# How the bf16 attention mask and bf16 identity get on chip: fp32 constants staged in SBUF and cast by VectorE, with the matching semaphore counts

A Trainium2 kernel in raw Bass, reviewed for correctness before it was run.

## The reference

~~~python
import numpy as np
import jax
import jax.numpy as jnp
def _softmax(x, axis=-1):
    return jax.nn.softmax(x, axis=axis)
def _gelu(x):
    return jax.nn.gelu(x, approximate=True)
def _silu(x):
    return jax.nn.silu(x)
def _sigmoid(x):
    return jax.nn.sigmoid(x)
def _layernorm(x, axis=-1, eps=1e-05):
    m = jnp.mean(x, axis=axis, keepdims=True)
    v = jnp.var(x, axis=axis, keepdims=True)
    return (x - m) / jnp.sqrt(v + eps)
def _scatter_add(tgt, idx, src, axis=0):
    return tgt.at[idx].add(src)
def _segment_sum(src, seg, n):
    return jax.ops.segment_sum(src, seg, n)
kernel_name = 'mk_prb_d1_jaxref_r8_dc0188'
def setup_inputs(seed: int=0):
    np.random.seed(seed)
    _w = jnp.asarray
    def _L0_attn_setup():
        import jax, jax.numpy as jnp
        import numpy as np
        B, S, D = (4, 512, 128)
        H = 8
        DK = D // H
        DV = D // H
        KLEPE = 5
        ROPE_BASE = 10000.0
        def rotate_half(x):
            x1, x2 = jnp.split(x, 2, axis=-1)
            return jnp.concatenate([-x2, x1], axis=-1)
        def rope_sin_cos(seq_len, dim):
            inv_freq = 1.0 / ROPE_BASE ** (jnp.arange(0, dim, 2, dtype=jnp.float32) / dim)
            freqs = jnp.arange(seq_len, dtype=jnp.float32)[:, None] * inv_freq[None, :]
            emb = jnp.concatenate([freqs, freqs], axis=-1)
            return (jnp.sin(emb), jnp.cos(emb))
        def mala_attn(q, k, v):
            sin, cos = rope_sin_cos(q.shape[1], q.shape[-1])
            sin, cos = (sin[None, :, None, :], cos[None, :, None, :])
            q = q * cos + rotate_half(q) * sin
            k = k * cos + rotate_half(k) * sin
            scale = q.shape[-1] ** (-0.5)
            seq_len = q.shape[1]
            kv = jnp.einsum('bshd,bshe->bhde', k, v)
            ksum = k.sum(axis=1)
            vsum = v.sum(axis=1)
            num = jnp.einsum('bshd,bhde->bshe', q, kv) * scale + vsum[:, None, :, :]
            den = jnp.einsum('bshd,bhd->bsh', q, ksum) * scale + seq_len
            return num / den[..., None]
        def lepe_conv(v, w, b):
            Bb, Ss = (v.shape[0], v.shape[1])
            x = v.transpose(0, 2, 3, 1).reshape(Bb, H * DV, Ss)
            y = jax.lax.conv_general_dilated(x, w, window_strides=(1,), padding=[(KLEPE // 2, KLEPE // 2)], dimension_numbers=('NCH', 'OIH', 'NCH'), feature_group_count=H * DV)
            y = y + b[None, :, None]
            return y.reshape(Bb, H, DV, Ss).transpose(0, 3, 1, 2)
        key = jax.random.key(seed)
        ks = jax.random.split(key, 8)
        w = 0.02
        return {'hidden_states': jax.random.normal(ks[0], (B, S, D), dtype=jnp.float32), 'Wq': jax.random.normal(ks[1], (D, D), dtype=jnp.float32) * w, 'Wk': jax.random.normal(ks[2], (D, D), dtype=jnp.float32) * w, 'Wv': jax.random.normal(ks[3], (D, D), dtype=jnp.float32) * w, 'Wg': jax.random.normal(ks[4], (D, D), dtype=jnp.float32) * w, 'Wo': jax.random.normal(ks[5], (D, D), dtype=jnp.float32) * w, 'lepe_w': jax.random.normal(ks[6], (D, 1, KLEPE), dtype=jnp.float32) * 0.1, 'lepe_b': jnp.zeros((D,), dtype=jnp.float32)}
    _L0_attn_in = _L0_attn_setup()
    def _L0_ffn_setup():
        import jax, jax.numpy as jnp
        import numpy as np
        DIM = 128
        DEPTH = 6
        HEADS = 16
        DIM_HEAD = 64
        WINDOW = 32
        INNER = HEADS * DIM_HEAD
        DIM_INNER = int(DIM * 4 * 2 / 3)
        QK_SCALE = 8.0
        def shift_tokens(t):
            a, s = jnp.split(t, 2, -1)
            s = jnp.pad(s, ((0, 0), (1, 0), (0, 0)))[:, :-1]
            return jnp.concatenate([a, s], -1)
        def l2norm(t):
            return t / jnp.maximum(jnp.linalg.norm(t, axis=-1, keepdims=True), 1e-12)
        def rotate_half(x):
            x1, x2 = jnp.split(x, 2, -1)
            return jnp.concatenate([-x2, x1], -1)
        def rotary_tables(n):
            half = jnp.arange(0, DIM_HEAD, 2, dtype=jnp.float32)
            inv_freq = 1.0 / 10000.0 ** (half / DIM_HEAD)
            t = jnp.arange(n, dtype=jnp.float32)
            freqs = t[:, None] * inv_freq[None, :]
            freqs = jnp.concatenate([freqs, freqs], -1)
            base_scale = (half + 0.4 * DIM_HEAD) / (1.4 * DIM_HEAD)
            power = (t - n // 2) / (WINDOW // 2)
            scale = base_scale[None, :] ** power[:, None]
            scale = jnp.concatenate([scale, scale], -1)
            return (freqs, scale)
        def local_attention(q, k, v):
            b, h, n, d = q.shape
            w = WINDOW
            nw = n // w
            bq = q.reshape(b, h, nw, w, d)
            bk = k.reshape(b, h, nw, w, d)
            bv = v.reshape(b, h, nw, w, d)
            def look(t):
                p = jnp.pad(t, ((0, 0), (0, 0), (1, 0), (0, 0), (0, 0)))
                return jnp.concatenate([p[:, :, :nw], p[:, :, 1:]], axis=3)
            bk2, bv2 = (look(bk), look(bv))
            seq = jnp.arange(n).reshape(nw, w)
            seq_p = jnp.pad(seq, ((1, 0), (0, 0)), constant_values=-1)
            jt = jnp.concatenate([seq_p[:nw], seq_p[1:]], axis=1)
            it = seq[:, :, None]
            jb = jt[:, None, :]
            mask = (it < jb) | (it > jb + w) | (jb == -1)
            sim = jnp.einsum('bhwie,bhwje->bhwij', bq, bk2) * QK_SCALE
            sim = jnp.where(mask, -jnp.finfo(sim.dtype).max, sim)
            attn = jax.nn.softmax(sim, -1)
            out = jnp.einsum('bhwij,bhwje->bhwie', attn, bv2)
            return out.reshape(b, h, n, d)
        def attn_layer(x, Wqkv, qs, ksc, Wo):
            b, n, _ = x.shape
            qkv = x @ Wqkv
            q, k, v = jnp.split(qkv, 3, -1)
            sh = lambda t: t.reshape(b, n, HEADS, DIM_HEAD).transpose(0, 2, 1, 3)
            q, k, v = (sh(q), sh(k), sh(v))
            q = l2norm(q) * qs
            k = l2norm(k) * ksc
            freqs, scale = rotary_tables(n)
            cos, sin = (jnp.cos(freqs), jnp.sin(freqs))
            q = q * cos * scale + rotate_half(q) * sin * scale
            inv = 1.0 / scale
            k = k * cos * inv + rotate_half(k) * sin * inv
            out = local_attention(q, k, v)
            out = out.transpose(0, 2, 1, 3).reshape(b, n, INNER)
            return out @ Wo
        def ffn_layer(x, g, bln, W1, b1, W2, b2):
            mu = x.mean(-1, keepdims=True)
            var = ((x - mu) ** 2).mean(-1, keepdims=True)
            xn = (x - mu) / jnp.sqrt(var + 1e-05) * g + bln
            hg = xn @ W1 + b1
            a, gate = jnp.split(hg, 2, -1)
            return a * jax.nn.gelu(gate, approximate=False) @ W2 + b2
        key = jax.random.key(seed)
        ks = jax.random.split(key, 8)
        B, N = (2, 256)
        init = lambda k, shape: jax.random.normal(k, shape, jnp.float32) * 0.02
        return {'x': jax.random.normal(ks[0], (B, N, DIM), jnp.float32), 'Wqkv': init(ks[1], (DEPTH, DIM, 3 * INNER)), 'q_scale': jnp.ones((DEPTH, DIM_HEAD), jnp.float32), 'k_scale': jnp.ones((DEPTH, DIM_HEAD), jnp.float32), 'Wo': init(ks[2], (DEPTH, INNER, DIM)), 'ln_g': jnp.ones((DEPTH, DIM), jnp.float32), 'ln_b': jnp.zeros((DEPTH, DIM), jnp.float32), 'W1': init(ks[3], (DEPTH, DIM, 2 * DIM_INNER)), 'b1': jnp.zeros((DEPTH, 2 * DIM_INNER), jnp.float32), 'W2': init(ks[4], (DEPTH, DIM_INNER, DIM)), 'b2': jnp.zeros((DEPTH, DIM), jnp.float32)}
    _L0_ffn_in = _L0_ffn_setup()
    _d = {'L0_attn_hidden_states': _L0_attn_in['hidden_states'], 'L0_attn_Wq': _L0_attn_in['Wq'], 'L0_attn_Wk': _L0_attn_in['Wk'], 'L0_attn_Wv': _L0_attn_in['Wv'], 'L0_attn_Wg': _L0_attn_in['Wg'], 'L0_attn_Wo': _L0_attn_in['Wo'], 'L0_attn_lepe_w': _L0_attn_in['lepe_w'], 'L0_attn_lepe_b': _L0_attn_in['lepe_b'], 'L0_ffn_Wqkv': _L0_ffn_in['Wqkv'], 'L0_ffn_q_scale': _L0_ffn_in['q_scale'], 'L0_ffn_k_scale': _L0_ffn_in['k_scale'], 'L0_ffn_Wo': _L0_ffn_in['Wo'], 'L0_ffn_ln_g': _L0_ffn_in['ln_g'], 'L0_ffn_ln_b': _L0_ffn_in['ln_b'], 'L0_ffn_W1': _L0_ffn_in['W1'], 'L0_ffn_b1': _L0_ffn_in['b1'], 'L0_ffn_W2': _L0_ffn_in['W2'], 'L0_ffn_b2': _L0_ffn_in['b2']}
    _x0 = _d['L0_attn_hidden_states']
    _d['L0_attn_hidden_states'] = jax.random.normal(jax.random.fold_in(jax.random.key(seed), 1), (1, 2048, 128), dtype=_x0.dtype)
    del _x0
    return _d
def reference(L0_attn_hidden_states, L0_attn_Wq, L0_attn_Wk, L0_attn_Wv, L0_attn_Wg, L0_attn_Wo, L0_attn_lepe_w, L0_attn_lepe_b, L0_ffn_Wqkv, L0_ffn_q_scale, L0_ffn_k_scale, L0_ffn_Wo, L0_ffn_ln_g, L0_ffn_ln_b, L0_ffn_W1, L0_ffn_b1, L0_ffn_W2, L0_ffn_b2):
    def _L0_attn_ref(hidden_states, Wq, Wk, Wv, Wg, Wo, lepe_w, lepe_b):
        import jax, jax.numpy as jnp
        import numpy as np
        B, S, D = (4, 512, 128)
        H = 8
        DK = D // H
        DV = D // H
        KLEPE = 5
        ROPE_BASE = 10000.0
        def rotate_half(x):
            x1, x2 = jnp.split(x, 2, axis=-1)
            return jnp.concatenate([-x2, x1], axis=-1)
        def rope_sin_cos(seq_len, dim):
            inv_freq = 1.0 / ROPE_BASE ** (jnp.arange(0, dim, 2, dtype=jnp.float32) / dim)
            freqs = jnp.arange(seq_len, dtype=jnp.float32)[:, None] * inv_freq[None, :]
            emb = jnp.concatenate([freqs, freqs], axis=-1)
            return (jnp.sin(emb), jnp.cos(emb))
        def mala_attn(q, k, v):
            sin, cos = rope_sin_cos(q.shape[1], q.shape[-1])
            sin, cos = (sin[None, :, None, :], cos[None, :, None, :])
            q = q * cos + rotate_half(q) * sin
            k = k * cos + rotate_half(k) * sin
            scale = q.shape[-1] ** (-0.5)
            seq_len = q.shape[1]
            kv = jnp.einsum('bshd,bshe->bhde', k, v)
            ksum = k.sum(axis=1)
            vsum = v.sum(axis=1)
            num = jnp.einsum('bshd,bhde->bshe', q, kv) * scale + vsum[:, None, :, :]
            den = jnp.einsum('bshd,bhd->bsh', q, ksum) * scale + seq_len
            return num / den[..., None]
        def lepe_conv(v, w, b):
            Bb, Ss = (v.shape[0], v.shape[1])
            x = v.transpose(0, 2, 3, 1).reshape(Bb, H * DV, Ss)
            y = jax.lax.conv_general_dilated(x, w, window_strides=(1,), padding=[(KLEPE // 2, KLEPE // 2)], dimension_numbers=('NCH', 'OIH', 'NCH'), feature_group_count=H * DV)
            y = y + b[None, :, None]
            return y.reshape(Bb, H, DV, Ss).transpose(0, 3, 1, 2)
        Bb, Ss, _ = hidden_states.shape
        q = (hidden_states @ Wq.T).reshape(Bb, Ss, H, DK)
        k = (hidden_states @ Wk.T).reshape(Bb, Ss, H, DK)
        v = (hidden_states @ Wv.T).reshape(Bb, Ss, H, DV)
        o_gate = hidden_states @ Wg.T
        o = mala_attn(q, k, v) + lepe_conv(v, lepe_w, lepe_b)
        o = o.reshape(Bb, Ss, H * DV) * o_gate
        return o @ Wo.T
    def _L0_ffn_ref(x, Wqkv, q_scale, k_scale, Wo, ln_g, ln_b, W1, b1, W2, b2):
        import jax, jax.numpy as jnp
        import numpy as np
        DIM = 128
        DEPTH = 6
        HEADS = 16
        DIM_HEAD = 64
        WINDOW = 32
        INNER = HEADS * DIM_HEAD
        DIM_INNER = int(DIM * 4 * 2 / 3)
        QK_SCALE = 8.0
        def shift_tokens(t):
            a, s = jnp.split(t, 2, -1)
            s = jnp.pad(s, ((0, 0), (1, 0), (0, 0)))[:, :-1]
            return jnp.concatenate([a, s], -1)
        def l2norm(t):
            return t / jnp.maximum(jnp.linalg.norm(t, axis=-1, keepdims=True), 1e-12)
        def rotate_half(x):
            x1, x2 = jnp.split(x, 2, -1)
            return jnp.concatenate([-x2, x1], -1)
        def rotary_tables(n):
            half = jnp.arange(0, DIM_HEAD, 2, dtype=jnp.float32)
            inv_freq = 1.0 / 10000.0 ** (half / DIM_HEAD)
            t = jnp.arange(n, dtype=jnp.float32)
            freqs = t[:, None] * inv_freq[None, :]
            freqs = jnp.concatenate([freqs, freqs], -1)
            base_scale = (half + 0.4 * DIM_HEAD) / (1.4 * DIM_HEAD)
            power = (t - n // 2) / (WINDOW // 2)
            scale = base_scale[None, :] ** power[:, None]
            scale = jnp.concatenate([scale, scale], -1)
            return (freqs, scale)
        def local_attention(q, k, v):
            b, h, n, d = q.shape
            w = WINDOW
            nw = n // w
            bq = q.reshape(b, h, nw, w, d)
            bk = k.reshape(b, h, nw, w, d)
            bv = v.reshape(b, h, nw, w, d)
            def look(t):
                p = jnp.pad(t, ((0, 0), (0, 0), (1, 0), (0, 0), (0, 0)))
                return jnp.concatenate([p[:, :, :nw], p[:, :, 1:]], axis=3)
            bk2, bv2 = (look(bk), look(bv))
            seq = jnp.arange(n).reshape(nw, w)
            seq_p = jnp.pad(seq, ((1, 0), (0, 0)), constant_values=-1)
            jt = jnp.concatenate([seq_p[:nw], seq_p[1:]], axis=1)
            it = seq[:, :, None]
            jb = jt[:, None, :]
            mask = (it < jb) | (it > jb + w) | (jb == -1)
            sim = jnp.einsum('bhwie,bhwje->bhwij', bq, bk2) * QK_SCALE
            sim = jnp.where(mask, -jnp.finfo(sim.dtype).max, sim)
            attn = jax.nn.softmax(sim, -1)
            out = jnp.einsum('bhwij,bhwje->bhwie', attn, bv2)
            return out.reshape(b, h, n, d)
        def attn_layer(x, Wqkv, qs, ksc, Wo):
            b, n, _ = x.shape
            qkv = x @ Wqkv
            q, k, v = jnp.split(qkv, 3, -1)
            sh = lambda t: t.reshape(b, n, HEADS, DIM_HEAD).transpose(0, 2, 1, 3)
            q, k, v = (sh(q), sh(k), sh(v))
            q = l2norm(q) * qs
            k = l2norm(k) * ksc
            freqs, scale = rotary_tables(n)
            cos, sin = (jnp.cos(freqs), jnp.sin(freqs))
            q = q * cos * scale + rotate_half(q) * sin * scale
            inv = 1.0 / scale
            k = k * cos * inv + rotate_half(k) * sin * inv
            out = local_attention(q, k, v)
            out = out.transpose(0, 2, 1, 3).reshape(b, n, INNER)
            return out @ Wo
        def ffn_layer(x, g, bln, W1, b1, W2, b2):
            mu = x.mean(-1, keepdims=True)
            var = ((x - mu) ** 2).mean(-1, keepdims=True)
            xn = (x - mu) / jnp.sqrt(var + 1e-05) * g + bln
            hg = xn @ W1 + b1
            a, gate = jnp.split(hg, 2, -1)
            return a * jax.nn.gelu(gate, approximate=False) @ W2 + b2
        for i in range(DEPTH):
            x = attn_layer(shift_tokens(x), Wqkv[i], q_scale[i], k_scale[i], Wo[i]) + x
            x = ffn_layer(shift_tokens(x), ln_g[i], ln_b[i], W1[i], b1[i], W2[i], b2[i]) + x
        return x
    x = L0_attn_hidden_states
    xn = _layernorm(x, axis=-1)
    x = x + _L0_attn_ref(xn, L0_attn_Wq, L0_attn_Wk, L0_attn_Wv, L0_attn_Wg, L0_attn_Wo, L0_attn_lepe_w, L0_attn_lepe_b) + _L0_ffn_ref(xn, L0_ffn_Wqkv, L0_ffn_q_scale, L0_ffn_k_scale, L0_ffn_Wo, L0_ffn_ln_g, L0_ffn_ln_b, L0_ffn_W1, L0_ffn_b1, L0_ffn_W2, L0_ffn_b2)
    return x
_drawn_inputs = setup_inputs
def setup_inputs(seed=0):
    import zlib
    import numpy as np
    out = dict(_drawn_inputs(seed))
    spreads = {'L0_attn_lepe_b': (0.0, 0.8),
     'L0_ffn_q_scale': (1.0, 0.6),
     'L0_ffn_k_scale': (1.0, 0.6),
     'L0_ffn_ln_g': (1.0, 0.6),
     'L0_ffn_ln_b': (0.0, 0.8),
     'L0_ffn_b1': (0.0, 0.8),
     'L0_ffn_b2': (0.0, 0.1)}
    factors = {'L0_attn_Wq': 8.0,
     'L0_attn_Wk': 8.0,
     'L0_attn_Wv': 8.0,
     'L0_attn_Wg': 8.0,
     'L0_attn_Wo': 8.0,
     'L0_attn_lepe_w': 8.0,
     'L0_ffn_W1': 3.641,
     'L0_ffn_W2': 3.573}
    for name, (base, spread) in spreads.items():
        noise = np.random.default_rng([zlib.crc32(name.encode()), seed]).standard_normal(out[name].shape)
        drawn = base * np.exp(spread * noise) if base else spread * noise
        out[name] = jnp.asarray(drawn.astype(out[name].dtype))
    for name, factor in factors.items():
        out[name] = (out[name] * factor).astype(out[name].dtype)
    return out
~~~

## The kernel before

This version passed the check below.

Parts that the change does not touch are left out, as marked.

~~~python
from contextlib import ExitStack
import concourse.bass as bass
import numpy as np
from concourse import mybir
F32 = mybir.dt.float32
F32R = mybir.dt.float32r
BF16 = mybir.dt.bfloat16
ALU = mybir.AluOpType
ACT = mybir.ActivationFunctionType
AX = mybir.AxisListType
P = 128
S = 2048
D = 128
T = 512
G = S // T
C = T // P
NCH = S // P
W = 32
NW = P // W
DEPTH = 6
H = 16
DH = 64
HP = H // 2
INNER = H * DH
F = 341
FT = [(0, 128), (128, 128), (256, 85)]
KEYS = 2 * W
H1, DK = 8, 16
KLEPE = 5
NEG = -1e25
TINY = 1e-24
LN_EPS = 1e-5
QK_SCALE = 8.0
QS, QSR, KS, KSR, LG, LB, B1A, B1G, B2 = 0, 1, 2, 3, 4, 5, 6, 9, 12
NV = 13
WQ, WQR, WK, WKR, WV = 0, 1, 2, 3, 4
def constants():
    import ml_dtypes
    f32 = np.float32
    t = np.arange(S, dtype=f32)
    half = np.arange(0, DH, 2, dtype=f32)
    inv_freq = (f32(1.0) / f32(10000.0) ** (half / f32(DH))).astype(f32)
    freqs = (t[:, None] * inv_freq[None, :]).astype(f32)
    base = ((half + f32(0.4 * DH)) / f32(1.4 * DH)).astype(f32)
    scale = (base[None, :] ** ((t - S // 2) / (W // 2)).astype(f32)[:, None]).astype(f32)
    cos, sin = np.cos(freqs), np.sin(freqs)
    both = lambda a: np.concatenate([a, a], 1)
    sign = np.concatenate([-np.ones(DH // 2, f32), np.ones(DH // 2, f32)])[None, :]
    per_token = [both(cos * scale), both(sin * scale) * sign, both(cos / scale), both(sin / scale) * sign]
    rope = np.stack([np.concatenate([a.T, a.T], 0) for a in per_token], 1).astype(f32)
    rope = np.ascontiguousarray(rope.reshape(P, 4, G, T).transpose(2, 0, 1, 3))
    inv1 = (f32(1.0) / f32(10000.0) ** (np.arange(0, DK, 2, dtype=f32) / f32(DK))).astype(f32)
    fr1 = (t[:, None] * inv1[None, :]).astype(f32)
    c1, s1 = both(np.cos(fr1)), both(np.sin(fr1))
    s1[:, :DK // 2] *= -1
    rope1 = np.stack([c1, s1], 1).astype(f32).reshape(NCH, P, 2, DK).transpose(1, 0, 2, 3)
    a = np.arange(P) % W
    kk = np.arange(KEYS)
    seen = (kk[None, :] >= a[:, None]) & (kk[None, :] <= a[:, None] + W)
    first = seen & ~((np.arange(P)[:, None] < W) & (kk[None, :] < W))
    mask = np.where(np.stack([first] + [seen] * (G - 1), 1), 0.0, NEG)
    ind = np.zeros((P, HP, W), f32)
    sel = np.zeros((P, HP, P), f32)
    for j in range(HP):
        for h in range(2):
            ind[h * DH:(h + 1) * DH, j, 2 * (j // 4) + h] = 1
            sel[W * (j % 4) + 2 * (j // 4) + h, j, h * DH:(h + 1) * DH] = 1
    blk = (np.arange(P)[:, None] // DK == np.arange(P)[None, :] // DK).astype(f32)
    return {
        "c_rope": rope,
        "c_rope1": np.ascontiguousarray(rope1),
        "c_mask": mask.astype(ml_dtypes.bfloat16),
        "c_identb": np.eye(P, dtype=f32).astype(ml_dtypes.bfloat16),
        "c_ident": np.eye(P, dtype=f32),
        "c_ind": ind,
        "c_sel": sel,
        "c_blk": blk,
    }
def program(nc, a):
    with ExitStack() as ctx:
        def sb(name, shape, dt=F32):
            return ctx.enter_context(nc.sbuf_tensor(name, shape, dt))
        def sem(name):
            return ctx.enter_context(nc.semaphore(name))
        ps = ctx.enter_context(nc.psum_tensor("ps", [P, 8, 512], F32))
        XA = sb("XA", [P, S])
        XB = sb("XB", [P, T])
        CA = sb("CA", [P, G + 1])
        CB = sb("CB", [P, G + 1])
        rope = sb("rope", [P, 4, T])
        wh = sb("wh", [P, 5 * INNER], F32R)
        wl = sb("wl", [P, 5 * INNER], F32R)
        wo = sb("wo", [P, HP, D])
        w1h = sb("w1h", [P, 2 * F], F32R)
        w1l = sb("w1l", [P, 2 * F], F32R)
        w2 = sb("w2", [P, 3, D])
        vec = sb("vec", [P, NV])
        Kb = sb("Kb", [P, HP, W + T])
        Qb = sb("Qb", [P, HP, T])
        UV = sb("UV", [P, 2, 2, T])
        sq = sb("sq", [P, 4, T])
        xs = sb("xs", [P, T])
        xh = sb("xh", [P, T], F32R)
        xl = sb("xl", [P, T], F32R)
        Vs = sb("Vs", [P, C, 2, 512])
        V2 = sb("V2", [P, 4 * C + 1, 512])
        E = sb("E", [P, HP, 2, KEYS])
        Pr = sb("Pr", [P, HP, 2, KEYS])
        PT = sb("PT", [P, HP, P])
        On = sb("On", [P, HP, 2, DH])
        OT = sb("OT", [P, HP, P])
        R = sb("R", [P, T])
        Rh = sb("Rh", [P, T], F32R)
        Rl = sb("Rl", [P, T], F32R)
# ... lines 115 to 117 left out
        ri = sb("ri", [P, HP, 2])
        mask = sb("mask", [P, G, KEYS], BF16)
        identb = sb("identb", [P, P], BF16)
        ident = sb("ident", [P, P])
        ind = sb("ind", [P, HP, W])
        sel = sb("sel", [P, HP, P], F32R)
# ... lines 124 to 127 left out
        Prflat = Pr[:, :, :, :].rearrange("p j r k -> p (j r k)")
        Hh = [Eflat[:, 0:T], Eflat[:, T:2 * T], Prflat[:, 0:T]]
        Vflat = Vs[:, :, :, :].rearrange("p c h n -> p (c h n)")
        wraw = Vflat[:, 0:3 * INNER]
        w1raw = Vflat[:, 3 * INNER:3 * INNER + 2 * F]
        V2flat = V2[:, :, :].rearrange("p w n -> p (w n)")
        xt = V2flat[:, 0:S].rearrange("p (c n) -> p c n", c=NCH)
        xn = V2flat[:, S:2 * S].rearrange("p (c n) -> p c n", c=NCH)
        vT = V2flat[:, 2 * S:3 * S + KLEPE - 1]
        Qflat = Qb[:, :, :].rearrange("p j t -> p (j t)")
        qT = Qflat[:, 0:S]
        wb = Qflat[:, S:S + 5 * P]
        kvs = Qflat[:, S + 5 * P:S + 6 * P]
        ksb = Qflat[:, S + 6 * P:S + 7 * P]
        blk = Qflat[:, S + 7 * P:S + 8 * P]
        lw = Qflat[:, S + 8 * P:S + 8 * P + KLEPE + 1]
        ksum = Qflat[:, S + 8 * P + 8:S + 8 * P + 9]
        vsum = Qflat[:, S + 8 * P + 9:S + 8 * P + 10]
        rope1 = rope[:, 0, :].rearrange("p (c a n) -> p c a n", c=NCH, a=2)
        stats = Pr[:, 0:4, :, :].rearrange("p j r n -> p (j r n)")[:, 0:6 * NCH].rearrange("p (c n) -> p c n", c=NCH)
        mv = Pr[:, 4:8, :, :].rearrange("p j r n -> p (j r n)")[:, 0:2 * NCH].rearrange("p (c n) -> p c n", c=NCH)
        rstd1 = On[:, 0, 0, 0:NCH]
        def split(x):
            return x.rearrange("p (h s f) -> p h s f", s=2, f=DH // 2)
        raws = [split(wraw[:, i * INNER:(i + 1) * INNER]) for i in range(3)]
        weight_blocks = [(WK, raws[1]), (WKR, raws[1][:, :, ::-1, :]), (WV, raws[2]), (WQ, raws[0]),
                         (WQR, raws[0][:, :, ::-1, :])]
        SEMS = """const_in x_in b1_in scratch_out out_done
            bn_done mv_done rs1_done xn_done xT_done qkv1_done u1_done qk1_done v1_done kv_done kvs_done
            qTp_done qT_done vTp_done vT_done f1_done cv_done o1_done y1_done x1_done memset_done pool_set sel_done
            tab_in w_in wh_done wl_done vec_in xa_done xs_act xs_dve xh_done xl_done proj_done sq_done rope_mul rot_done
            norm_done rc_done ln_done r_done rhl_done rkb_done khat_done rqt_done rq_done vproj_done vs_done
            v2_slot v2_in k_halo s_done e_done m_done sub_done p_done rs_done ri_done pt_done pts_done o_done
            on_done ot_done ots_done wo_done xb_done z_act z_dve mu_done zc_done zsq_done var_done vare_done
            zln_done rstd_done zr_done zn_done zh_done zl_done h_done gelu_done hm_done w2_done
            fin_done fin_sum""".split()
        s = {name: sem(name) for name in SEMS}
        block = ctx.enter_context(nc.Block())
        @block.sync
        def _(e):
            e.dma_start(xt, a["x"].rearrange("(c p) n -> p c n", p=P)).then_inc(s["x_in"], 16)
            for dst, src in ((ident[:, :], a["c_ident"]), (identb[:, :], a["c_identb"]), (mask[:, :, :], a["c_mask"]),
                             (ind[:, :, :], a["c_ind"]), (Kb[:, :, 0:P], a["c_sel"])):
                e.dma_start(dst, src).then_inc(s["const_in"], 16)
            for i, name in enumerate(("Wq", "Wk", "Wv", "Wg", "Wo")):
                e.dma_start(wb[:, i * P:(i + 1) * P], a[name]).then_inc(s["b1_in"], 16)
            e.dma_start(blk, a["c_blk"]).then_inc(s["b1_in"], 16)
            e.dma_start(lw, a["lepe"]).then_inc(s["b1_in"], 16)
            e.dma_start(rope1, a["c_rope1"]).then_inc(s["b1_in"], 16)
            def layer_weights(l):
                e.dma_start(wraw, a["Wqkv"][bass.ds(l, 1)].rearrange("o p n -> p (o n)")).then_inc(s["w_in"], 16)
                e.dma_start(w1raw, a["W1"][bass.ds(l, 1)].rearrange("o p n -> p (o n)")).then_inc(s["w_in"], 16)
            layer_weights(0)
            e.wait_ge(s["x1_done"], G)
            e.dma_start(a["scratch"].rearrange("(c p) n -> p c n", p=P), xt).then_inc(s["scratch_out"], 16)
            e.wait_ge(s["scratch_out"], 16)
            with e.Fori(0, DEPTH) as l:
                e.wait_ge(s["xa_done"], l * G + G)
                e.dma_start(wo[:, :, :], a["Wo2"][bass.ds(l, 1)].rearrange("o p j n -> p (o j) n")).then_inc(s["vec_in"], 16)
                e.dma_start(w2[:, :, :], a["W2"][bass.ds(l, 1)].rearrange("o p j n -> p (o j) n")).then_inc(s["vec_in"], 16)
                e.dma_start(vec[:, :], a["vec"][bass.ds(l, 1)].rearrange("o p n -> p (o n)")).then_inc(s["vec_in"], 16)
                with e.Fori(0, G) as g:
                    n = l * G + g
                    e.wait_ge(s["xh_done"], n + 1)
                    e.dma_start(rope[:, :, :], a["c_rope"][bass.ds(g, 1)].rearrange("o p i t -> p (o i) t")).then_inc(s["tab_in"], 16)
                    e.wait_ge(s["vs_done"], n * C + C)
                    e.wait_ge(s["v2_slot"], n * 2 + 2)
                    for par in range(2):
                        for own in range(2):
                            for w in range(NW):
                                p0 = par * DH + own * W
                                first = w + 1 - own
                                e.dma_start(V2[p0:p0 + W, first:first + 4 * C - 3:4, :],
                                            Vs[w * W:(w + 1) * W, :, par, :]).then_inc(s["v2_in"], 16)
                e.wait_ge(s["v2_in"], (l * G + G) * 256)
                layer_weights(l + 1)
            e.wait_ge(s["xa_done"], (DEPTH + 1) * G)
            e.dma_start(xt, a["scratch"].rearrange("(c p) n -> p c n", p=P)).then_inc(s["scratch_out"], 16)
            out = a["out"].rearrange("(c p) n -> p c n", p=P)
            for g in range(G):
                e.wait_ge(s["fin_sum"], g + 1)
                e.dma_start(out[:, g * C:(g + 1) * C, :], xt[:, g * C:(g + 1) * C, :]).then_inc(s["out_done"], 16)
            e.wait_ge(s["out_done"], 16 * G)
            e.wait_ge(s["w_in"], 32 * (DEPTH + 1))
        @block.tensor
        def _(e):
            def mm(out, lhsT, rhs, start=True, stop=True, **kw):
                return e.matmul(out, lhsT, rhs, start=start, stop=stop, **kw)
            def mm3(out, hi, lo, mh, ml, start=True, stop=True):
                mm(out, hi, mh, start, False)
                mm(out, lo, mh, False, False)
                return mm(out, hi, ml, False, stop)
            e.wait_ge(s["const_in"], 80)
            e.wait_ge(s["memset_done"], 6)
            for g in range(G):
                for c in range(C):
                    e.wait_ge(s["xn_done"], g * C + c + 1)
                    ins = e.transpose(ps[:, g, c * P:(c + 1) * P], xn[:, g * C + c, :], ident[:, :])
                ins.then_inc(s["xT_done"], 1)
            e.wait_ge(s["b1_in"], 16 * 8)
            def kv_sums(c):
                e.wait_ge(s["qk1_done"], c + 1)
                e.wait_ge(s["v1_done"], c + 1)
                b = c % 2
                k_t = UV[:, b, 1, P:2 * P]
                v_t = sq[:, b, 0:P]
                mm(ps[:, 2, 0:P + 1], k_t, sq[:, b, 0:P + 1], c == 0, c == NCH - 1)
                mm(ps[:, 3, 0:1], v_t, sq[:, b, P:P + 1], c == 0, c == NCH - 1)
                if c >= 4 and c % 2 == 0:
                    e.wait_ge(s["qT_done"], c // 2 - 1)
                e.transpose(ps[:, 4 + (c // 2) % 2, (c % 2) * P:(c % 2 + 1) * P], UV[:, b, 1, 0:P],
                            ident[:, :]).then_inc(s["kv_done"], 1)
            e.wait_ge(s["xa_done"], G)
            for c in range(NCH):
                if c >= 2:
                    e.wait_ge(s["u1_done"], 3 * (c - 1))
                    e.wait_ge(s["v1_done"], c - 1)
                mm(ps[:, c % 2, 0:2 * P], XA[:, c * P:(c + 1) * P], wb[:, 0:2 * P])
                mm(ps[:, 6 + c % 2, 0:P], XA[:, c * P:(c + 1) * P], wb[:, 2 * P:3 * P]).then_inc(s["qkv1_done"], 1)
                if c >= 1:
                    kv_sums(c - 1)
            kv_sums(NCH - 1)
            e.wait_ge(s["u1_done"], 3 * NCH)
            e.wait_ge(s["v1_done"], NCH)
            for g in range(G):
                if g >= 2:
                    e.wait_ge(s["vT_done"], g - 1)
                mm(ps[:, g % 2, :], wb[:, 2 * P:3 * P], XA[:, g * T:(g + 1) * T]).then_inc(s["vTp_done"], 1)
            e.wait_ge(s["kvs_done"], 4)
            e.wait_ge(s["qT_done"], NCH // 2)
            for g in range(G):
                if g >= 1:
                    e.wait_ge(s["o1_done"], g)
                mm(ps[:, 4, :], wb[:, 3 * P:4 * P], XA[:, g * T:(g + 1) * T])
                mm(ps[:, 5, :], kvs, qT[:, g * T:(g + 1) * T])
                mm(ps[:, 6, :], ksb, qT[:, g * T:(g + 1) * T]).then_inc(s["f1_done"], 1)
                e.wait_ge(s["o1_done"], g + 1)
                if g >= 1:
                    e.wait_ge(s["x1_done"], g)
                for c in range(C):
                    ins = mm(ps[:, 7, c * P:(c + 1) * P], sq[:, 3, c * P:(c + 1) * P], wb[:, 4 * P:5 * P])
                ins.then_inc(s["y1_done"], 1)
            e.wait_ge(s["x1_done"], G)
            e.wait_ge(s["sel_done"], 1)
            with e.Fori(0, DEPTH) as l:
                with e.Fori(0, G) as g:
                    n = l * G + g
                    e.wait_ge(s["wh_done"], l * 6 + 6)
                    e.wait_ge(s["wl_done"], l * 6 + 6)
                    e.wait_ge(s["xh_done"], n + 1)
                    e.wait_ge(s["xl_done"], n + 1)
                    def qk_tile(t):
                        if t >= 2:
                            e.wait_ge(s["sq_done"], n * 16 + t - 1)
                            e.wait_ge(s["rope_mul"], n * 32 + 2 * (t - 1))
                        first = (WK if t < HP else WQ) * INNER + (t % HP) * P
                        for r in range(2):
                            c0 = first + r * INNER
                            ins = mm3(ps[:, 2 * (t % 2) + r, :], wh[:, c0:c0 + P], wl[:, c0:c0 + P], xh[:, :], xl[:, :])
                        ins.then_inc(s["proj_done"], 1)
                    def norms(q4):
                        e.wait_ge(s["sq_done"], n * 16 + 4 * q4 + 4)
                        if q4 == 2:
                            e.wait_ge(s["rc_done"], n * 2 + 1)
                        for i in range(4):
                            ins = mm(ps[i * W:(i + 1) * W, 6, :], ind[:, (4 * q4 + i) % HP, :], sq[:, i, :],
                                     q4 % 2 == 0, q4 % 2 == 1, tile_position=(0, i * W))
                        ins.then_inc(s["norm_done"], 1)
                    def v_chunk(c):
                        if c >= 1:
                            e.wait_ge(s["vs_done"], n * C + c)
                        for r in range(2):
                            rhs = lambda t: t[:, WV * INNER:].rearrange("p (j h f) -> p h j f", h=2, f=DH)[:, r]
                            ins = mm3(ps[:, 4 + r, :], xh[:, c * P:(c + 1) * P], xl[:, c * P:(c + 1) * P], rhs(wh), rhs(wl))
                        ins.then_inc(s["vproj_done"], 1)
                    def spread(j):
                        if j == 0:
                            e.wait_ge(s["rhl_done"], n * 2 + 2)
                        else:
                            e.wait_ge(s["khat_done"], n * HP + j)
                        mm(ps[:, 7, :], sel[:, j, :], Rh[:, :], True, False)
                        mm(ps[:, 7, :], sel[:, j, :], Rl[:, :], False, True).then_inc(s["rkb_done"], 1)
                    for t in range(2 * HP):
                        qk_tile(t)
                        if t in (4, 8, 12):
# ... lines 313 to 322 left out
                    for c in range(C):
                        ins = e.transpose(ps[:, 7, c * P:(c + 1) * P], R[:, c * P:(c + 1) * P], ident[:, :])
                    ins.then_inc(s["rqt_done"], 1)
                    def scores(c):
# ... lines 327 to 330 left out
                        for r in range(2):
                            m = mask[:, bass.ds(g, 1), :] if c == 0 else mask[:, G - 1:G, :]
                            mm(ps[:, r, :].rearrange("p (j k) -> p j k", j=HP), identb[:, :],
                               m.broadcast_to([P, HP, KEYS]), True, False, skip_group_check=True)
                        for j in range(HP):
                            for r in range(2):
                                for w in range(NW):
                                    c0 = c * P + w * W
                                    rows = slice(r * DH, (r + 1) * DH)
                                    ins = mm(ps[w * W:(w + 1) * W, r, j * KEYS:(j + 1) * KEYS], Qb[rows, j, c0:c0 + W],
                                             Kb[rows, j, c0:c0 + KEYS], False, True, skip_group_check=True,
                                             tile_position=(r * DH, w * W))
                        ins.then_inc(s["s_done"], 1)
                    def transpose_p(c):
                        e.wait_ge(s["p_done"], n * C + c + 1)
                        for j in range(HP):
                            if c >= 2 and j % 4 == 0:
                                e.wait_ge(s["ots_done"], n * 8 + 2 * (c - 2) + j // 4 + 1)
                            ins = e.transpose(ps[:, 2 + j // 4, (j % 4) * P:(j % 4 + 1) * P],
                                              Pr[:, j, :, :], ident[:, :])
                            if j % 4 == 3:
                                ins.then_inc(s["pt_done"], 1)
                    def attend(c):
# ... lines 354 to 357 left out
                        e.wait_ge(s["pts_done"], n * 8 + 2 * c + 2)
                        mm(ps[:, 4, 0:1], identb[:, :], identb[:, 0:1])
                        for j in range(HP):
                            for r in range(2):
# ... lines 362 to 366 left out
                    def out_proj(c):
                        e.wait_ge(s["on_done"], n * C + c + 1)
                        for j in range(HP):
                            if j % 4 == 0 and c < C - 1:
                                e.wait_ge(s["pts_done"], n * 8 + 2 * (c + 1) + j // 4 + 1)
                            ins = e.transpose(ps[:, 2 + j // 4, (j % 4) * P:(j % 4 + 1) * P],
                                              On[:, j, :, :], ident[:, :])
                            if j % 4 == 3:
                                ins.then_inc(s["ot_done"], 1)
# ... lines 376 to 389 left out
                    out_proj(C - 1)
                    e.wait_ge(s["z_act"], n * 2 + 2)
                    e.wait_ge(s["z_dve"], n * 2 + 2)
                    mm(ps[:, 7, :], mean[:, :], xs[:, :]).then_inc(s["mu_done"], 1)
                    e.wait_ge(s["zsq_done"], n + 1)
                    mm(ps[:, 6, :], mean[:, :], sq[:, 0, :]).then_inc(s["var_done"], 1)
                    e.wait_ge(s["zh_done"], n + 1)
                    e.wait_ge(s["zl_done"], n + 1)
                    for i, (f0, m) in enumerate(FT):
                        for r, c0 in ((0, F + f0), (1, f0)):
                            mm3(ps[0:m, 2 * i + r, :], w1h[:, c0:c0 + m], w1l[:, c0:c0 + m], xh[:, :],
                                xl[:, :]).then_inc(s["h_done"], 1)
                    for i, (f0, m) in enumerate(FT):
                        e.wait_ge(s["hm_done"], n * 3 + i + 1)
                        ins = mm(ps[:, 7, :], w2[0:m, i, :], Hh[i][0:m, :], i == 0, i == 2)
                    ins.then_inc(s["w2_done"], 1)
            e.wait_ge(s["xa_done"], (DEPTH + 1) * G)
            for g in range(G):
                for c in range(C):
                    ins = e.transpose(ps[:, g, c * P:(c + 1) * P], XA[:, (g * C + c) * P:(g * C + c + 1) * P], ident[:, :])
                ins.then_inc(s["fin_done"], 1)
        @block.vector
        def _(e):
            e.memset(mean[:, :], 1.0 / D).then_inc(s["memset_done"], 1)
            e.memset(CA[:, :], 0.0).then_inc(s["memset_done"], 1)
            e.memset(CB[:, :], 0.0).then_inc(s["memset_done"], 1)
            e.memset(sq[:, 0:2, P:P + 1], 1.0).then_inc(s["memset_done"], 1)
            e.memset(vT[:, 0:2], 0.0).then_inc(s["memset_done"], 1)
            e.memset(vT[:, S + 2:S + 4], 0.0).then_inc(s["memset_done"], 1)
            e.wait_ge(s["x_in"], 16)
            for c in range(NCH):
                e.bn_stats(stats[:, c, :], xt[:, c, :]).then_inc(s["bn_done"], 1)
            for c in range(NCH):
                e.wait_ge(s["bn_done"], c + 1)
                e.bn_aggr(mv[:, c, :], stats[:, c, :]).then_inc(s["mv_done"], 1)
            e.wait_ge(s["mv_done"], NCH)
            e.tensor_scalar(rstd1, mv[:, :, 1], LN_EPS, None, ALU.add).then_inc(s["mv_done"], 1)
            e.wait_ge(s["rs1_done"], 2)
            for c in range(NCH):
                e.tensor_scalar(xn[:, c, :], xt[:, c, :], mv[:, c, 0:1], rstd1[:, c:c + 1], ALU.subtract,
                                ALU.mult).then_inc(s["xn_done"], 1)
            e.wait_ge(s["const_in"], 80)
            e.tensor_copy(sel[:, :, :], Kb[:, :, 0:P]).then_inc(s["sel_done"], 1)
            for g in range(G):
                e.wait_ge(s["xT_done"], g + 1)
                e.tensor_copy(XA[:, g * T:(g + 1) * T], ps[:, g, :]).then_inc(s["xa_done"], 1)
            e.wait_ge(s["b1_in"], 16 * 8)
            hd = DK // 2
            for c in range(NCH):
                e.wait_ge(s["qkv1_done"], c + 1)
                if c >= 2:
                    e.wait_ge(s["qk1_done"], c - 1)
                src = ps[:, c % 2, 0:2 * P].rearrange("p (h d) -> p h d", d=DK)
                u = UV[:, c % 2, 0, 0:2 * P].rearrange("p (h d) -> p h d", d=DK)
                v = UV[:, c % 2, 0, 2 * P:4 * P].rearrange("p (h d) -> p h d", d=DK)
                tab = lambda i, d0, d1: rope1[:, c, i:i + 1, d0:d1].broadcast_to([P, 2 * H1, d1 - d0])
                e.tensor_tensor(u, src, tab(0, 0, DK), ALU.mult).then_inc(s["u1_done"], 1)
                e.tensor_tensor(v[:, :, 0:hd], src[:, :, hd:DK], tab(1, 0, hd), ALU.mult).then_inc(s["u1_done"], 1)
                e.tensor_tensor(v[:, :, hd:DK], src[:, :, 0:hd], tab(1, hd, DK), ALU.mult).then_inc(s["u1_done"], 1)
                e.wait_ge(s["u1_done"], 3 * c + 3)
                if c >= 2:
                    e.wait_ge(s["kv_done"], c - 1)
                e.tensor_tensor(UV[:, c % 2, 1, 0:2 * P], UV[:, c % 2, 0, 0:2 * P], UV[:, c % 2, 0, 2 * P:4 * P],
                                ALU.add).then_inc(s["qk1_done"], 1)
            e.wait_ge(s["kv_done"], NCH)
            e.tensor_copy(ksum, ps[:, 2, P:P + 1]).then_inc(s["kvs_done"], 1)
            e.tensor_copy(vsum, ps[:, 3, 0:1]).then_inc(s["kvs_done"], 1)
            e.tensor_tensor(kvs, ps[:, 2, 0:P], blk, ALU.mult).then_inc(s["kvs_done"], 1)
            e.wait_ge(s["kvs_done"], 3)
            e.tensor_scalar(ksb, blk, ksum, None, ALU.mult).then_inc(s["kvs_done"], 1)
            e.wait_ge(s["vT_done"], G)
            acc, den, num, o1 = sq[:, 0, :], sq[:, 1, :], sq[:, 2, :], sq[:, 3, :]
            for g in range(G):
                k = g * (KLEPE + 5)
                e.tensor_scalar(acc, vT[:, g * T:g * T + T], lw[:, 0:1], lw[:, KLEPE:KLEPE + 1], ALU.mult,
                                ALU.add).then_inc(s["cv_done"], 1)
                for i in range(1, KLEPE):
                    e.wait_ge(s["cv_done"], k + i)
                    e.scalar_tensor_tensor(acc, vT[:, g * T + i:g * T + i + T], lw[:, i:i + 1], acc, ALU.mult,
                                           ALU.add).then_inc(s["cv_done"], 1)
                k += KLEPE
                e.wait_ge(s["f1_done"], g + 1)
                e.tensor_scalar(den, ps[:, 6, :], float(DK) ** -0.5, float(S), ALU.mult, ALU.add).then_inc(s["cv_done"], 1)
                e.tensor_scalar(num, ps[:, 5, :], float(DK) ** -0.5, None, ALU.mult).then_inc(s["cv_done"], 1)
                e.wait_ge(s["cv_done"], k + 1)
                e.reciprocal(den, den).then_inc(s["cv_done"], 1)
                e.wait_ge(s["cv_done"], k + 3)
                e.scalar_tensor_tensor(num, num, vsum, den, ALU.add, ALU.mult).then_inc(s["cv_done"], 1)
                e.wait_ge(s["cv_done"], k + 4)
                e.tensor_tensor(num, num, acc, ALU.add).then_inc(s["cv_done"], 1)
                e.wait_ge(s["cv_done"], k + 5)
                if g >= 1:
                    e.wait_ge(s["y1_done"], g)
                e.tensor_tensor(o1, ps[:, 4, :], num, ALU.mult).then_inc(s["o1_done"], 1)
                e.wait_ge(s["y1_done"], g + 1)
                xg = xt[:, g * C:(g + 1) * C, :]
                e.tensor_tensor(xg, ps[:, 7, :].rearrange("p (c n) -> p c n", c=C), xg, ALU.add).then_inc(s["x1_done"], 1)
            with e.Fori(0, DEPTH) as l:
                e.wait_ge(s["vec_in"], l * 48 + 48)
                for i, (b, src) in enumerate(weight_blocks):
                    e.wait_ge(s["wh_done"], l * 6 + i + 1)
                    o = slice(b * INNER, (b + 1) * INNER)
                    e.tensor_tensor(split(wl[:, o]), src, split(wh[:, o]), ALU.subtract).then_inc(s["wl_done"], 1)
                e.wait_ge(s["wh_done"], l * 6 + 6)
                e.tensor_tensor(w1l[:, :], w1raw, w1h[:, :], ALU.subtract).then_inc(s["wl_done"], 1)
                e.wait_ge(s["sel_done"], 1)
                e.wait_ge(s["vec_in"], l * 48 + 48)
                e.memset(Kb[:, :, T:T + W], 0.0).then_inc(s["k_halo"], 1)
                with e.Fori(0, G) as g:
                    n = l * G + g
                    e.wait_ge(s["xa_done"], n + 1)
                    e.wait_ge(s["k_halo"], n + l + 1)
                    e.tensor_copy(Kb[:, :, 0:W], Kb[:, :, T:T + W]).then_inc(s["k_halo"], 1)
                    e.tensor_copy(xs[D // 2:, 0:1], CA[D // 2:, bass.ds(g, 1)]).then_inc(s["xs_dve"], 1)
                    e.tensor_copy(CA[:, bass.ds(g + 1, 1)], XA[:, bass.ds(g * T + T - 1, 1)]).then_inc(s["xs_dve"], 1)
                    e.wait_ge(s["xh_done"], n + 1)
                    e.wait_ge(s["xs_dve"], n * 2 + 2)
                    e.tensor_tensor(xl[:, :], xs[:, :], xh[:, :], ALU.subtract).then_inc(s["xl_done"], 1)
                    def rope_tile(t):
                        e.wait_ge(s["proj_done"], n * 16 + t + 1)
                        if t >= 2:
                            e.wait_ge(s["rot_done"], n * 16 + t - 1)
                        for r in range(2):
                            v, i = (KS, 2) if t < HP else (QS, 0)
                            if r == 1:
                                e.wait_ge(s["sq_done"], n * 16 + t + 1)
                            e.scalar_tensor_tensor(UV[:, t % 2, r, :], ps[:, 2 * (t % 2) + r, :], vec[:, v + r:v + r + 1],
                                                   rope[:, i + r, :], ALU.mult, ALU.mult).then_inc(s["rope_mul"], 1)
                    def normalise_k(j):
                        e.wait_ge(s["rkb_done"], n * HP + j + 1)
                        e.wait_ge(s["rot_done"], n * 16 + j + 1)
                        kj = Kb[:, j, W:]
                        e.tensor_tensor(kj, ps[:, 7, :], kj, ALU.mult).then_inc(s["khat_done"], 1)
                    e.wait_ge(s["tab_in"], n * 16 + 16)
                    for t in range(2 * HP):
                        rope_tile(t)
                        if t == 8:
                            e.wait_ge(s["norm_done"], n * 4 + 2)
                            e.tensor_scalar(R[:, :], ps[:, 6, :], TINY, None, ALU.max).then_inc(s["rc_done"], 1)
                        if t == 10:
                            e.wait_ge(s["r_done"], n * 2 + 1)
                            e.tensor_copy(Rh[:, :], R[:, :]).then_inc(s["rhl_done"], 1)
                            e.wait_ge(s["rhl_done"], n * 2 + 1)
                            e.tensor_tensor(Rl[:, :], R[:, :], Rh[:, :], ALU.subtract).then_inc(s["rhl_done"], 1)
                        if t >= 11:
                            normalise_k(t - 11)
                    for j in range(5, HP):
# ... lines 537 to 545 left out
                    def banks(b0):
                        return ps[:, b0:b0 + 2, :].rearrange("p r (j k) -> p r j k", k=KEYS)
                    def parity_first(x):
                        return x.rearrange("p j r k -> p r j k")
                    def heads(x):
                        return x.rearrange("p j r k -> p (j r) k")
                    def scale_max(c):
# ... lines 553 to 557 left out
                        e.tensor_tensor(parity_first(E[:, :, :, :]), banks(0),
                                        rq[:, c].unsqueeze(3).broadcast_to([P, 2, HP, KEYS]), ALU.mult).then_inc(s["e_done"], 1)
                        e.wait_ge(s["e_done"], n * C + c + 1)
                        e.tensor_reduce(mx[:, :, :].rearrange("p j r -> p (j r)"), heads(E[:, :, :, :]), AX.X,
# ... lines 562 to 613 left out
        def _(e):
# ... lines 615 to 635 left out
            with e.Fori(0, DEPTH) as l:
                e.wait_ge(s["w_in"], l * 32 + 32)
                e.wait_ge(s["vec_in"], l * 48 + 48)
                for b, src in weight_blocks:
                    act(split(wh[:, b * INNER:(b + 1) * INNER]), src).then_inc(s["wh_done"], 1)
                act(w1h[:, :], w1raw).then_inc(s["wh_done"], 1)
                with e.Fori(0, G) as g:
# ... lines 643 to 714 left out
        def _(e):
            e.memset(V2[:, 4 * C, :], 0.0).then_inc(s["pool_set"], 1)
            e.memset(ln256[:, :], float(np.log(256.0))).then_inc(s["pool_set"], 1)
            with e.Fori(0, DEPTH) as l:
                with e.Fori(0, G) as g:
                    n = l * G + g
                    e.wait_ge(s["k_halo"], n + l + 2)
                    for t in range(2 * HP):
                        e.wait_ge(s["rope_mul"], n * 32 + 2 * t + 2)
                        dst = Kb[:, t, W:] if t < HP else Qb[:, t - HP, :]
                        e.tensor_tensor(dst, UV[:, t % 2, 0, :], UV[:, t % 2, 1, :], ALU.add).then_inc(s["rot_done"], 1)
                    for c in range(C):
                        e.wait_ge(s["m_done"], n * C + c + 1)
                        ev = E[:, :, :, :].rearrange("p j r k -> p (j r) k")
                        m = mx[:, :, :].rearrange("p j r -> p (j r)").unsqueeze(2).broadcast_to([P, H, KEYS])
                        e.tensor_tensor(ev, ev, m, ALU.subtract).then_inc(s["sub_done"], 1)
def kernel(**inputs):
    import numpy as _np
    import concourse.bacc as _bacc
    from concourse import mybir as _mybir
    from concourse.bass_utils import run_bass_kernel_spmd as _run
    inp = {k: _np.ascontiguousarray(v) for k, v in inputs.items()}
    A = lambda k: inp["L0_attn_" + k]
    B = lambda k: inp["L0_ffn_" + k]
# ... lines 739 to 761 left out
    aps = {k: nc.dram_tensor("in_" + k, v.shape, _mybir.dt.from_np(v.dtype), kind="ExternalInput").ap()
           for k, v in arrays.items()}
    aps["out"] = nc.dram_tensor("out_0", (S, D), _mybir.dt.float32, kind="ExternalOutput").ap()
    aps["scratch"] = nc.dram_tensor("scratch", (S, D), _mybir.dt.float32, kind="Internal").ap()
# ... lines 766 to 769 left out
~~~

## The change

The kernel should no longer take bf16 arrays as inputs. The mask is now passed in fp32, loaded into columns of `Kb` that are idle during the prologue, and cast into the bf16 `mask` tile by VectorE, as `sel` already is. `identb` is cast from the fp32 `ident` already on chip, which saves one DMA. The `const_in` and `sel_done` counts are adjusted to four loads and three casts.

~~~diff
--- before.py
+++ after.py
@@ -34,9 +34,8 @@
 QS, QSR, KS, KSR, LG, LB, B1A, B1G, B2 = 0, 1, 2, 3, 4, 5, 6, 9, 12
 NV = 13
 WQ, WQR, WK, WKR, WV = 0, 1, 2, 3, 4
 def constants():
-    import ml_dtypes
     f32 = np.float32
     t = np.arange(S, dtype=f32)
     half = np.arange(0, DH, 2, dtype=f32)
     inv_freq = (f32(1.0) / f32(10000.0) ** (half / f32(DH))).astype(f32)
@@ -68,10 +67,9 @@
     blk = (np.arange(P)[:, None] // DK == np.arange(P)[None, :] // DK).astype(f32)
     return {
         "c_rope": rope,
         "c_rope1": np.ascontiguousarray(rope1),
-        "c_mask": mask.astype(ml_dtypes.bfloat16),
-        "c_identb": np.eye(P, dtype=f32).astype(ml_dtypes.bfloat16),
+        "c_mask": mask.astype(f32),
         "c_ident": np.eye(P, dtype=f32),
         "c_ind": ind,
         "c_sel": sel,
         "c_blk": blk,
@@ -165,9 +163,9 @@
         block = ctx.enter_context(nc.Block())
         @block.sync
         def _(e):
             e.dma_start(xt, a["x"].rearrange("(c p) n -> p c n", p=P)).then_inc(s["x_in"], 16)
-            for dst, src in ((ident[:, :], a["c_ident"]), (identb[:, :], a["c_identb"]), (mask[:, :, :], a["c_mask"]),
+            for dst, src in ((ident[:, :], a["c_ident"]), (Kb[:, 0:G, P:P + KEYS], a["c_mask"]),
                              (ind[:, :, :], a["c_ind"]), (Kb[:, :, 0:P], a["c_sel"])):
                 e.dma_start(dst, src).then_inc(s["const_in"], 16)
             for i, name in enumerate(("Wq", "Wk", "Wv", "Wg", "Wo")):
                 e.dma_start(wb[:, i * P:(i + 1) * P], a[name]).then_inc(s["b1_in"], 16)
@@ -216,9 +214,9 @@
             def mm3(out, hi, lo, mh, ml, start=True, stop=True):
                 mm(out, hi, mh, start, False)
                 mm(out, lo, mh, False, False)
                 return mm(out, hi, ml, False, stop)
-            e.wait_ge(s["const_in"], 80)
+            e.wait_ge(s["const_in"], 64)
             e.wait_ge(s["memset_done"], 6)
             for g in range(G):
                 for c in range(C):
                     e.wait_ge(s["xn_done"], g * C + c + 1)
@@ -267,9 +265,9 @@
                 for c in range(C):
                     ins = mm(ps[:, 7, c * P:(c + 1) * P], sq[:, 3, c * P:(c + 1) * P], wb[:, 4 * P:5 * P])
                 ins.then_inc(s["y1_done"], 1)
             e.wait_ge(s["x1_done"], G)
-            e.wait_ge(s["sel_done"], 1)
+            e.wait_ge(s["sel_done"], 3)
             with e.Fori(0, DEPTH) as l:
                 with e.Fori(0, G) as g:
                     n = l * G + g
                     e.wait_ge(s["wh_done"], l * 6 + 6)
@@ -427,10 +425,12 @@
             e.wait_ge(s["rs1_done"], 2)
             for c in range(NCH):
                 e.tensor_scalar(xn[:, c, :], xt[:, c, :], mv[:, c, 0:1], rstd1[:, c:c + 1], ALU.subtract,
                                 ALU.mult).then_inc(s["xn_done"], 1)
-            e.wait_ge(s["const_in"], 80)
+            e.wait_ge(s["const_in"], 64)
             e.tensor_copy(sel[:, :, :], Kb[:, :, 0:P]).then_inc(s["sel_done"], 1)
+            e.tensor_copy(mask[:, :, :], Kb[:, 0:G, P:P + KEYS]).then_inc(s["sel_done"], 1)
+            e.tensor_copy(identb[:, :], ident[:, :]).then_inc(s["sel_done"], 1)
             for g in range(G):
                 e.wait_ge(s["xT_done"], g + 1)
                 e.tensor_copy(XA[:, g * T:(g + 1) * T], ps[:, g, :]).then_inc(s["xa_done"], 1)
             e.wait_ge(s["b1_in"], 16 * 8)
@@ -491,9 +491,9 @@
                     o = slice(b * INNER, (b + 1) * INNER)
                     e.tensor_tensor(split(wl[:, o]), src, split(wh[:, o]), ALU.subtract).then_inc(s["wl_done"], 1)
                 e.wait_ge(s["wh_done"], l * 6 + 6)
                 e.tensor_tensor(w1l[:, :], w1raw, w1h[:, :], ALU.subtract).then_inc(s["wl_done"], 1)
-                e.wait_ge(s["sel_done"], 1)
+                e.wait_ge(s["sel_done"], 3)
                 e.wait_ge(s["vec_in"], l * 48 + 48)
                 e.memset(Kb[:, :, T:T + W], 0.0).then_inc(s["k_halo"], 1)
                 with e.Fori(0, G) as g:
                     n = l * G + g
~~~

## The check

The check is the build for the chip, then a run in the instruction-level simulator with its race detector on. The run must end, and the outputs must be finite and agree with the reference within bounds. The ways it can end:

A. it passes
B. a data race: two accesses to the same memory (SBUF, PSUM or DRAM) that nothing orders, a PSUM bank conflict among them
C. a semaphore race: a wait that different increments can meet, or an increment or clear that is not ordered with a wait and can change what the wait sees
D. deadlock or hang: instructions wait on each other for ever, whether the build finds the cycle, the simulator stops, or the run times out
E. NaN or inf turns up in an output or on the way
F. wrong values: finite, but they differ from the reference by more than the check allows
G. a read of memory that was never written or still holds another tile's data, or an access out of bounds
H. the build refuses the kernel: no space, an operand or instruction that the hardware rules do not allow, or a check of the builder such as low-precision accumulation
I. the chip stops the program with an error

## The review, before the run

**`const_in`.** The sync queue now issues four DMAs on it: `ident`, the mask, `ind` and `c_sel`. The total is 4 × 16 = 64. Both visible waits, on TensorE and VectorE, now read `e.wait_ge(s["const_in"], 64)`. Each waits for the full total, so no partial completions can meet it. A wait for 80 left elsewhere would hang. GpSimd is shown whole and has none. The ScalarE prologue is not shown, but nothing visible suggests it needs `ident`, `ind`, `sel` or the mask.

**Staging in `Kb`.** `Kb` is `[128, 8, 544]` fp32. The mask goes to `Kb[:, 0:G, P:P + KEYS]`, which is slots 0–3, columns 128–191. `c_sel` goes to columns 0–127 of all eight slots. The two DMAs write disjoint bytes. The source comes from `np.stack([first] + [seen] * (G - 1), 1)`, so it is `[128, 4, 64]` and matches the destination. Both sides are fp32. The page "DMA: Bandwidth & Descriptors" allows a casting DMA only from GpSimd, and this one on the sync queue casts nothing. No visible prologue view aliases `Kb`; the large aliases are on `Qb`, `Vs`, `V2`, `E` and `Pr`.

**Reuse of the staging columns.** Four later writers touch `Kb`.
- The VectorE memset covers columns 512–543 and follows `e.wait_ge(s["sel_done"], 3)`.
- The VectorE halo copy into `Kb[:, :, 0:W]` follows the same wait.
- GpSimd writes `Kb[:, t, W:]`, which does cover 128–191. It first waits for `k_halo` at `n + l + 2`, which is 2 on the first trip. The second increment is the halo copy, issued after VectorE saw `sel_done` at 3. All three casts have therefore finished before GpSimd overwrites the staged mask.
- `normalise_k` comes later still, behind `rot_done`.

**`sel_done`.** Three VectorE copies add 1 each: `sel`, `mask`, `identb`. The visible waits ask for 3, the final total, so one is met only when all three have completed. The semaphore is never incremented again, so repeating the VectorE wait in each of the six layers is harmless.

**Readers of `mask` and `identb`.** All visible uses are TensorE instructions inside the layer loop: the mask matmul in `scores` and `mm(ps[:, 4, 0:1], identb[:, :], identb[:, 0:1])` in `attend`. TensorE passes `e.wait_ge(s["sel_done"], 3)` once before the loop. Neither tile is written afterwards. The prologue transposes use fp32 `ident`, covered by the `const_in` wait. VectorE reading `ident` for the cast while TensorE reads it is two reads and no conflict.

**VectorE order.** The three copies do not depend on one another: `sel` and `mask` read disjoint DMA-written columns of `Kb`, and `identb` reads `ident`. No same-engine read-after-write needs a new wait.

**Deadlock.** The casts stand where the `sel` copy already stood, before the `xT_done` waits. They wait only on DMAs that sync issues with no wait before them. No new cycle appears.

**Uninitialised reads.** The DMA fills all 128 × 4 × 64 mask elements. `ident` is fully loaded. The casts write all of `mask` and `identb`.

**Numerics.** The mask values are 0 and -1e25, both in range for fp32 and bf16. One cast from fp32 gives bf16 values equivalent to the host's, and any rounding difference on -1e25 would not matter to the softmax. The identity holds only 0 and 1, which are exact. The matmul operand dtypes and accumulation flags are unchanged.

**Build.** SBUF allocations are unchanged. `tensor_copy` fp32 to bf16 between SBUF tiles is an ordinary VectorE cast. The `ml_dtypes` import was local to `constants()`, and both of its uses are gone. `c_identb` has no remaining visible reader.

**Least trusted place.** The reuse of `Kb` columns 128–191 under the `sel_done` and `k_halo` chain, together with the unseen ScalarE prologue. The first closes by the quoted waits; the second has no visible reason to name `const_in`.

Chances: A 95%, B 1%, C 0.5%, D 1%, E 0.5%, F 0.5%, G 0.5%, H 0.8%, I 0.2%.

Forecast: A.

## The result

The version passed the check.

## Which parts matter

Each of these was run through the same check:

- the change without its part at lines 220 to 220 (from `e.wait_ge(s["const_in"], 80)`) of the kernel before: deadlocked ("DeadlockException: Deadlock detected! / simulate(): machine quiescent with 11 timeline(s) still parked — deadlock: /   core 0 I-1544: parked on SemWait { wait: SyncWait { sync_type: semaphore, id: 109, ant_name: Some("xT_done"), wait_mode: sem_ge_imm, wait_value: Some(1), wait_reg: None }, receive_overhead_ns: 7 }")
- the change without its part at lines 271 to 271 (from `e.wait_ge(s["sel_done"], 1)`) of the kernel before: passed the check
- the change without its part at lines 431 to 495 (from `e.wait_ge(s["const_in"], 80)`) of the kernel before: deadlocked ("DeadlockException: Deadlock detected! / simulate(): machine quiescent with 28 timeline(s) still parked — deadlock: /   core 0 I-1540: parked on SemWait { wait: SyncWait { sync_type: semaphore, id: 100, ant_name: Some("const_in"), wait_mode: sem_ge_imm, wait_value: Some(80), wait_reg: None }, receive_overhead_ns: 7 }")

## Why

The riskiest place is the `const_in` count. The new code loads `ident`, the mask, `ind` and `c_sel` on it, four loads of 16 each, so the total is 64. Both visible waits were lowered to `e.wait_ge(s["const_in"], 64)`. That is the full total, so each passes only when all four loads have landed.

Two runs settle that both edits are needed.

- **TensorE wait left at 80.** In code order, sync issues the four loads with no wait before them. TensorE reaches its `const_in` wait before its first transpose. VectorE reaches `e.wait_ge(s["xT_done"], g + 1)` after its casts. TensorE waits for 80 where only 64 can come, so it never issues the transposes, and VectorE waits for TensorE. The tool reports an instruction parked on `xT_done` with wait value 1. That TensorE stands at `const_in` is read from the code, since the printed message does not show it.
- **VectorE part left out.** This restores the VectorE wait for 80 and drops the two new casts and the VectorE wait for `sel_done` at 3. The message shows a wait on `const_in` at 80. Sync's loads come first and stop at 64, so nothing can meet it. TensorE's later `sel_done` wait for 3 would have failed too, because only one increment would remain.

The second doubtful place is TensorE reading `mask` and `identb` before VectorE has cast them. The new TensorE line is `e.wait_ge(s["sel_done"], 3)`, and the three copies add one each. With this wait left at 1 the check still passed, so the line is not the only thing that orders the reads. The code offers a second path. VectorE waits for `sel_done` at 3 before it starts its group loop, and there it increments `xl_done`. TensorE waits for `e.wait_ge(s["xl_done"], n + 1)` at the top of every trip, before any use of the two tiles. The three copies also stand, in VectorE's in-order queue, ahead of the `x1_done` increments that TensorE waits for. The run does not tell which of these carried it.

The third place is the staged mask in `Kb[:, 0:G, P:P + KEYS]`, columns 128 to 191 of slots 0 to 3. It does not overlap `c_sel` in columns 0 to 127. The first visible writer over it is GpSimd with `Kb[:, t, W:]`. GpSimd waits for `k_halo` at `n + l + 2`, which is 2 on the first trip. Both of those increments come from VectorE after its `sel_done` wait for 3, so the mask cast has finished by then. Lowering only that VectorE wait to 1 would remove this explicit wait, but both `k_halo` increments would still stand behind the mask cast in VectorE's in-order queue, and GpSimd's `rope_mul` wait before each write would still stand behind TensorE's `sel_done` wait for 3, through `proj_done`. Whether the check would notice is not run.

The load itself must not cast, because it is issued from sync. The source became fp32 with `mask.astype(f32)` to match `Kb`, so it is a plain copy. Keeping a bf16 source would have asked for a casting DMA on a queue that cannot do one; not run. The values 0 and 1 are exact in bf16. The value -1e25 is in range, and a rounding difference there does not reach the softmax.

No run settles whether the `k_halo` chain is needed on its own, nor whether the TensorE `sel_done` wait for 3 is needed once the VectorE one is lowered.

## On a chip

The pass does not show how VectorE on a chip rounds -1e25 when it casts it to bf16; nothing shown measures this, though the code needs only a very large negative value. The four loads share one semaphore, which is sound on a chip because both visible waits ask for the full 64, and the Trainium skill's page "DMA: Bandwidth & Descriptors" says that only the full count means all data has landed.

## The review in hindsight

The forecast was right. The deciding step was the count "The total is 4 × 16 = 64", checked against both visible waits, with the remark that "A wait for 80 left elsewhere would hang". The two runs that put back a wait for 80 both deadlocked, as that remark says.

The `Kb` reuse was traced to concrete lines: `k_halo` at 2 on the first trip, both increments after the VectorE `sel_done` wait. No run contradicts this, and none tests it alone.

One step was right but did not name a second cover. For the readers of `mask` and `identb`, the review rested the order on "TensorE passes `e.wait_ge(s["sel_done"], 3)` once before the loop." The run with that wait left at 1 passed, so the reads have other cover. The VectorE wait for `sel_done` at 3, followed by `xl_done` and TensorE's wait on it, could have been read from the printed code.

## What to carry to other kernels

When a change removes or adds a DMA on a shared counting semaphore, recount the total and visit every engine that waits on it: here a wait left at 80 against a total of 64 deadlocked the kernel on either engine, though the VectorE run put back other lines as well. The first parked wait that the tool prints may be on a different semaphore from the stale one, as with `xT_done`, so follow the waiter back to the engine that should have produced it. A wait that looks essential can be covered by another chain, so trace every path from writer to reader before calling it the only guard. When a load is redirected into a staging buffer of another dtype, make source and destination agree unless GpSimd issues the DMA.
